# A change to a kernel

A Trainium2 kernel in Tile for eight cores. Each change is traced through the code before it is run; then its result is given, and at the end why.

## The inputs

From the reference program:

~~~python
kernel_name = 'mk_flamingo_gated_d1_seqx_r8_c3ecbb'
~~~

The reference program's inputs, by name, type and shape, before any split over the cores:

~~~text
x: bfloat16 [16, 256, 128]
ctx_512: bfloat16 [16, 64, 64]
g_xattn: bfloat16 [1]
g_ffn: bfloat16 [1]
L0_xattn_Wk: bfloat16 [128, 128]
L0_xattn_bk: bfloat16 [128]
L0_xattn_Wq: bfloat16 [128, 128]
L0_xattn_bq: bfloat16 [128]
L0_xattn_Wv: bfloat16 [128, 128]
L0_xattn_bv: bfloat16 [128]
L0_xattn_Wck: bfloat16 [64, 128]
L0_xattn_bck: bfloat16 [128]
L0_xattn_Wcq: bfloat16 [128, 128]
L0_xattn_bcq: bfloat16 [128]
L0_xattn_Wcv: bfloat16 [64, 128]
L0_xattn_bcv: bfloat16 [128]
L0_xattn_Wp: bfloat16 [128, 128]
L0_xattn_bp: bfloat16 [128]
L0_ffn_gate_w: bfloat16 [16, 128]
L0_ffn_w1: bfloat16 [16, 64, 128]
L0_ffn_w3: bfloat16 [16, 64, 128]
L0_ffn_w2: bfloat16 [16, 128, 64]
L0_ffn_sw1: bfloat16 [64, 128]
L0_ffn_sw3: bfloat16 [64, 128]
L0_ffn_sw2: bfloat16 [128, 64]
~~~

## The kernel

This version passes the check below.

~~~python
from contextlib import ExitStack
from concourse import mybir
from concourse.libnrt import CoreAddress
from concourse.replica_groups import get_dma_mask_from_physical, logical_to_physical_core_id
BF = mybir.dt.bfloat16
F32 = mybir.dt.float32
AF = mybir.ActivationFunctionType
OP = mybir.AluOpType
AX = mybir.AxisListType
ET = mybir.EngineType
SCALE = float(1.0 / 8.0 ** 0.5)
UNITS = [(0, 0), (0, 1), (1, 1), (1, 0)]
def input_shard_spec():
    eight = ("core_a", "core_b", "hbm")
    return {"x": (eight, None, None), "ctx_512": (eight, None, None)}
def kernel(tc, ins, outs):
    nc = tc.nc
    out = outs[0]
    X = {k.replace("L0_xattn_", "").replace("L0_ffn_", ""): v for k, v in ins.items()}
    with ExitStack() as es:
        man = es.enter_context(ExitStack())
        man.enter_context(tc.manual_schedule())
        cst = es.enter_context(tc.sbuf_pool(name="cst", bufs=1))
        wrk = es.enter_context(tc.sbuf_pool(name="wrk", bufs=2))
        pS = es.enter_context(tc.psum_pool(name="pS", bufs=2))
        pB = es.enter_context(tc.psum_pool(name="pB", bufs=1))
        def ct(shape, dt, name):
            return cst.tile(shape, dt, name=name, tag=name)
        def spair(dt=F32, n=512):
            return pS.tile([128, 2, n], dt, name="S", tag="S")
        def bank(dt=F32, n=512):
            return pB.tile([128, n], dt, name="bk", tag="bk", bufs=2)
        xp = ct([128, 2, 2, 128], BF, "xp")
        xv = X["x"][:, :, :].rearrange("b (w p) c -> p b w c", w=2)
        W = {n: ct([64 if n in ("Wck", "Wcv") else 128, 128], BF, "t" + n)
             for n in ("Wq", "Wk", "Wv", "Wcq", "Wck", "Wcv", "Wp")}
        ctxn = ct([128, 64], BF, "ctxn")
        bcol = ct([128, 4], BF, "bcol")
        gcol = ct([128, 2], BF, "gcol")
        brow2 = ct([1, 2, 128], BF, "brow2")
        bprow = ct([1, 128], BF, "bprow")
        gn = ct([16, 128], BF, "gn")
        w1n = ct([128, 9, 128], BF, "w1n")
        w3n = ct([128, 9, 128], BF, "w3n")
        w2n = ct([128, 17, 64], BF, "w2n")
        def ldw(q, n):
            q.dma_start(out=W[n][:], in_=X[n][:, :])
        nc.sync.dma_start(out=xp[:, 0], in_=xv[:, 0])
        nc.scalar.dma_start(out=ctxn[:], in_=X["ctx_512"][:, :, :].flatten_outer_dims())
        nc.sync.dma_start(out=xp[:, 1], in_=xv[:, 1])
        ldw(nc.scalar, "Wck")
        nc.scalar.preload_act_table_set("natural_log_exp_and_others")
        ldw(nc.sync, "Wk")
        ldw(nc.sync, "Wq")
        nc.sync.dma_start(out=brow2[:, 0, :], in_=X["bq"][:].unsqueeze(0))
        ldw(nc.sync, "Wcq")
        nc.sync.dma_start(out=brow2[:, 1, :], in_=X["bcq"][:].unsqueeze(0))
        ldw(nc.sync, "Wv")
        ldw(nc.sync, "Wcv")
        ldw(nc.sync, "Wp")
        nc.sync.dma_start(out=gcol[:, 0:1], in_=X["g_xattn"][:].unsqueeze(0).broadcast_to([128, 1]))
        nc.sync.dma_start(out=gcol[:, 1:2], in_=X["g_ffn"][:].unsqueeze(0).broadcast_to([128, 1]))
        for i, n in ((2, "bv"), (3, "bcv")):
            nc.sync.dma_start(out=bcol[:, i:i + 1], in_=X[n][:].unsqueeze(1))
        nc.sync.dma_start(out=bprow[:], in_=X["bp"][:].unsqueeze(0))
        nc.sync.dma_start(out=w3n[:, 0:8, :], in_=X["w3"][:, :, :].rearrange("e (q g) d -> (e q) g d", g=8))
        nc.sync.dma_start(out=w3n[0:64, 8, :], in_=X["sw3"][:, :])
        nc.sync.dma_start(out=gn[:], in_=X["gate_w"][:, :])
        nc.sync.dma_start(out=w1n[:, 0:8, :], in_=X["w1"][:, :, :].rearrange("e (q g) d -> (e q) g d", g=8))
        nc.sync.dma_start(out=w1n[0:64, 8, :], in_=X["sw1"][:, :])
        nc.sync.dma_start(out=w2n[:, 0:16, :], in_=X["w2"][:, :, :].rearrange("e d h -> d e h"))
        nc.sync.dma_start(out=w2n[:, 16, :], in_=X["sw2"][:, :])
        ident = ct([128, 128], BF, "ident")
        epst = ct([128, 2], F32, "epst")
        QQ = ct([128, 2, 4, 2, 256], BF, "QQ")
        VB = ct([128, 2, 4, 8, 18], BF, "VB")
        VC = ct([128, 2, 8, 18], BF, "VC")
        neg = ct([128, 2, 64], BF, "neg")
        ones1 = ct([1, 256], BF, "ones1")
        NP = 4
        P = [ct([128, 2, 512], BF, f"P{k}") for k in range(NP)]
        PC = [ct([128, 2, 512], BF, f"PC{k}") for k in range(2)]
        hm = ct([128, 4], F32, "hm")
        w2T = ct([128, 9, 128], BF, "w2T")
        nc.gpsimd.memset(ident[:], 1.0)
        nc.gpsimd.affine_select(out=ident[:], in_=ident[:], pattern=[[1, 128]], compare_op=OP.is_equal,
                                fill=0.0, base=0, channel_multiplier=-1)
        nc.vector.memset(epst[:, 0:1], 1e-5)
        nc.vector.memset(epst[:, 1:2], -0.5)
        nc.vector.memset(ones1[:], 1.0)
        nc.vector.memset(QQ[:, 0], 0.0)
        nc.gpsimd.memset(neg[:], 0.0)
        for h in range(2):
            o = neg[64 * h:64 * h + 64]
            nc.gpsimd.affine_select(out=o, in_=o, pattern=[[0, 2], [1, 64]], compare_op=OP.is_ge, fill=-1e30, base=0,
                                    channel_multiplier=-1)
        nc.gpsimd.memset(VB[:], 0.0)
        nc.gpsimd.memset(VC[:], 0.0)
        for h in range(2):
            sl = slice(64 * h, 64 * h + 64)
            nc.gpsimd.memset(VB[sl, :, :, :, 9 * h + 8:9 * h + 9], 1.0)
            nc.gpsimd.memset(VC[sl, :, :, 9 * h + 8:9 * h + 9], 1.0)
        for k in range(NP):
            nc.gpsimd.memset(P[k][:, :, 0:64], 0.0)
        nc.gpsimd.memset(QQ[:, 1], 0.0)
        nc.gpsimd.memset(w1n[64:128, 8, :], 0.0)
        nc.gpsimd.memset(w3n[64:128, 8, :], 0.0)
        nc.gpsimd.memset(w2T[64:128, 8, :], 0.0)
        def stats(mv, w, src, tag):
            st = wrk.tile([128, 6], F32, name="st" + tag, tag="st")
            nc.vector.bn_stats(out=st[:], in_=src)
            nc.vector.bn_aggr(out=mv[:, w, :], in_=st[:])
        def rstd_pool(rs, var):
            nc.vector.tensor_scalar(out=rs, in0=var, scalar1=1e-5, scalar2=None, op0=OP.add)
            nc.gpsimd.tensor_tensor(out=rs, in0=rs, in1=epst[:, 1:2].broadcast_to(list(rs.shape)), op=OP.pow)
        def norm(dst, src, mean, rs, eng=nc.vector):
            eng.tensor_scalar(out=dst, in0=src, scalar1=mean, scalar2=rs, op0=OP.subtract, op1=OP.mult)
        xn = ct([128, 2, 2, 128], BF, "xn")
        xnT = ct([128, 2, 256], BF, "xnT")
        ctxT = ct([64, 128], BF, "ctxT")
        kT = ct([128, 2, 256], BF, "kT")
        qT = wrk.tile([128, 512], BF, name="qT", tag="qT")
        KP = [ct([128, 2, 4, 2, 64], BF, f"KP{s}") for s in range(2)]
        KC = [ct([128, 2, 2, 64], BF, f"KC{s}") for s in range(2)]
        mvA = ct([128, 2, 2, 2], F32, "mvA")
        rsA = ct([128, 2, 2], F32, "rsA")
        def ln1_stats(b):
            for w in range(2):
                stats(mvA[:, b], w, xp[:, b, w, :], "a")
        def ln1_norm(b, eng):
            for w in range(2):
                norm(xn[:, b, w, :], xp[:, b, w, :], mvA[:, b, w, 0:1], rsA[:, b, w:w + 1], eng)
        def ln1_T(b):
            t = bank(BF, 1024)
            for w in range(2):
                nc.tensor.transpose(t[:, w * 128:w * 128 + 128], xn[:, b, w, :], ident[:])
            nc.vector.tensor_copy(xnT[:, b, :], t[:, 0:256])
        def kmask(b, s, eng):
            for h in range(2):
                eng.tensor_scalar(out=KP[s][:, b, :, h, :], in0=kT[:, b, :].rearrange("c (m k) -> c m k", k=64),
                                  scalar1=hm[:, 2 * s + h:2 * s + h + 1], scalar2=None, op0=OP.mult)
        def vproj(b):
            t = bank()
            for a in range(2):
                nc.tensor.matmul(t[:, a * 128:a * 128 + 128], lhsT=xnT[:, b, a * 128:a * 128 + 128], rhs=W["Wv"][:],
                                 start=True, stop=True)
            for h in range(2):
                for o in range(2):
                    src = t[64 * o:64 * o + 64, 0:256].rearrange("k (a p e d) -> k a p e d", a=2, e=2, d=8)[:, :, :, h, :]
                    dst = VB[64 * h:64 * h + 64, b].rearrange("k (a o) p e -> k a o p e", o=2)[:, :, o, :, 9 * h:9 * h + 8]
                    nc.vector.tensor_copy(dst, src)
        def vcproj():
            t = bank()
            nc.tensor.matmul(t[:, 0:128], lhsT=ctxT[:], rhs=W["Wcv"][:], start=True, stop=True)
            for h in range(2):
                for b in range(2):
                    src = t[64 * b:64 * b + 64, 0:128].rearrange("k (p e d) -> k p e d", e=2, d=8)[:, :, h, :]
                    nc.vector.tensor_copy(VC[64 * h:64 * h + 64, b, :, 9 * h:9 * h + 8], src)
        def qproj(b):
            t = bank()
            for j, n in enumerate(("Wq", "Wcq")):
                o = t[:, 256 * j:256 * j + 256]
                nc.tensor.matmul(o, lhsT=W[n][:], rhs=xnT[:, b, :], start=True, stop=False)
                nc.tensor.matmul(o, lhsT=brow2[:, j, :], rhs=ones1[:], start=False, stop=True)
            return t
        def qgroup(b, i):
            r = slice(32 * i, 32 * i + 32)
            return r, QQ[r, b, i].rearrange("p j q -> p (j q)")
        nctr = [0]
        class Item:
            pass
        def mk_item(u, kind, prs):
            it = Item()
            it.u, it.kind, it.prs = u, kind, prs
            return it
        def scores(it):
            b, qt = UNITS[it.u]
            q0 = 128 * qt
            S = it.S = spair()
            if it.kind == "C":
                it.P = PC[b]
                for pr in range(8):
                    i, s = pr // 2, pr % 2
                    nc.tensor.matmul(S[:, pr // 4, (pr % 4) * 128:(pr % 4) * 128 + 128],
                                     lhsT=KC[s][:, b].rearrange("c h k -> c (h k)"),
                                     rhs=QQ[:, b, i, 1, q0:q0 + 128], start=True, stop=True)
                nc.scalar.activation(out=it.P[:], in_=S[:], func=AF.Exp, scale=SCALE)
                return
            it.P = P[nctr[0] % NP]
            nctr[0] += 1
            if it.kind == "B":
                blocks = [(0, 64, 1, 64), (64, 128, 0, 0)]
                n = 320
            else:
                blocks = [(0, 64, 3, 192), (64, 128, 2, 128), (192, 128, 1, 128), (320, 128, 0, 128)]
                n = 448
            for x, pr in enumerate(it.prs):
                i, s = pr // 2, pr % 2
                for j, (c0, w, m, qa) in enumerate(blocks):
                    nc.tensor.matmul(S[:, x, c0:c0 + w], lhsT=KP[s][:, b, m].rearrange("c h k -> c (h k)"),
                                     rhs=QQ[:, b, i, 0, qa:qa + w], start=j == 0, stop=False, skip_group_check=True)
                if it.kind == "B":
                    nc.tensor.matmul(S[:, x, 192:320], lhsT=KC[s][:, b].rearrange("c h k -> c (h k)"),
                                     rhs=QQ[:, b, i, 1, q0:q0 + 128], start=False, stop=False, skip_group_check=True)
                nc.tensor.matmul(S[:, x, 0:128], lhsT=ident[:], rhs=neg[:].rearrange("p a q -> p (a q)"),
                                 start=False, stop=True, skip_group_check=True)
            nc.scalar.activation(out=it.P[:, :, 64:64 + n], in_=S[:, :, 0:n], func=AF.Exp, scale=SCALE)
        Yt = {}
        def pv(it):
            b, qt = UNITS[it.u]
            if it.u not in Yt:
                Yt[it.u] = pB.tile([128, 2, 8, 18], F32, name="Y", tag="Y", bufs=1)
            Y = Yt[it.u]
            Pk = it.P
            if it.kind == "C":
                for pr in range(8):
                    nc.tensor.matmul(Y[:, 1, pr, :], lhsT=Pk[:, pr // 4, (pr % 4) * 128:(pr % 4) * 128 + 128],
                                     rhs=VC[:, b, pr, :], start=True, stop=True)
                return
            ms = [1, 0] if it.kind == "B" else [3, 2, 1, 0]
            for x, pr in enumerate(it.prs):
                for j, m in enumerate(ms):
                    nc.tensor.matmul(Y[:, 0, pr, :], lhsT=Pk[:, x, 128 * j:128 * j + 128], rhs=VB[:, b, m, pr, :],
                                     start=j == 0, stop=j == len(ms) - 1)
                if it.kind == "B":
                    nc.tensor.matmul(Y[:, 1, pr, :], lhsT=Pk[:, x, 256:384], rhs=VC[:, b, pr, :], start=True, stop=True)
        tg = ct([128, 2], F32, "tg")
        Wps = ct([128, 128], BF, "Wps")
        brow = ct([1, 128], BF, "brow")
        bvc = ct([128, 1], BF, "bvc")
        w1T = ct([128, 9, 128], BF, "w1T")
        w3T = ct([128, 9, 128], BF, "w3T")
        gT = ct([128, 16], BF, "gT")
        def gates():
            nc.scalar.activation(out=tg[:], in_=gcol[:], func=AF.Exp, scale=2.0)
            nc.vector.tensor_scalar(out=tg[:], in0=tg[:], scalar1=1.0, scalar2=None, op0=OP.add)
            nc.vector.reciprocal(tg[:], tg[:])
            nc.vector.tensor_scalar(out=tg[:], in0=tg[:], scalar1=-2.0, scalar2=1.0, op0=OP.mult, op1=OP.add)
            nc.vector.tensor_scalar(out=Wps[:], in0=W["Wp"][:], scalar1=tg[:, 0:1], scalar2=None, op0=OP.mult)
            nc.vector.tensor_tensor(out=bvc[:], in0=bcol[:, 2:3], in1=bcol[:, 3:4], op=OP.add)
        def bias_row():
            t = bank()
            nc.tensor.matmul(t[0:1, 0:128], lhsT=bvc[:], rhs=Wps[:], start=True, stop=True)
            nc.vector.scalar_tensor_tensor(out=brow[:], in0=bprow[:], scalar=tg[0:1, 0:1], in1=t[0:1, 0:128],
                                           op0=OP.mult, op1=OP.add)
        def wT(src, dst, g0, n):
            t = bank(BF, 1024)
            for g in range(n):
                nc.tensor.transpose(t[:, g * 128:g * 128 + 128], src[:, g0 + g, :], ident[:])
            nc.vector.tensor_copy(dst[:, g0:g0 + n, :].rearrange("p g c -> p (g c)"), t[:, 0:n * 128])
        def gTprep():
            t = bank(BF, 1024)
            nc.tensor.transpose(t[:, 0:16], gn[:], ident[0:16, 0:16])
            nc.vector.tensor_copy(gT[:], t[:, 0:16])
        def w2prep(part):
            t = bank(BF, 1024)
            if part < 2:
                w2v = w2n[:, 0:16, :].rearrange("d e (q g) -> d g e q", g=8)
                for g in range(4):
                    nc.tensor.transpose(t[:, g * 128:g * 128 + 128], w2v[:, 4 * part + g, :, :], ident[:])
                nc.vector.tensor_scalar(out=w2T[:, 4 * part:4 * part + 4, :].rearrange("p g c -> p (g c)"),
                                        in0=t[:, 0:512], scalar1=tg[:, 1:2], scalar2=None, op0=OP.mult)
            else:
                nc.tensor.transpose(t[0:64, 0:128], w2n[:, 16, :], ident[:])
                nc.vector.tensor_scalar(out=w2T[0:64, 8, :], in0=t[0:64, 0:128], scalar1=tg[0:64, 1:2], scalar2=None,
                                        op0=OP.mult)
        x1 = pB.tile([128, 4, 128], F32, name="x1", tag="x1", bufs=1)
        res = ct([128, 4, 128], BF, "res")
        def chain(u, last):
            b, qt = UNITS[u]
            Y = Yt[u]
            rc = wrk.tile([128, 2, 16], F32, name="rc", tag="rc")
            yn = wrk.tile([128, 2, 128], BF, name="yn", tag="yn")
            yv = Y[:].rearrange("p s a (e d) -> p s (a e) d", d=9)
            nc.vector.reciprocal(rc[:], yv[:, :, :, 8])
            nc.vector.tensor_tensor(out=yn[:].rearrange("p s (h d) -> p s h d", d=8), in0=yv[:, :, :, 0:8],
                                    in1=rc[:].unsqueeze(3).broadcast_to([128, 2, 16, 8]), op=OP.mult)
            xo = x1[:, u, :]
            nc.tensor.matmul(xo, lhsT=ident[:], rhs=xp[:, b, qt, :], start=u == 0, stop=False, skip_group_check=True)
            nc.tensor.matmul(xo, lhsT=ones1[:, 0:128], rhs=brow[:], start=False, stop=False, skip_group_check=True)
            yield
            t = bank()
            for s in range(2):
                nc.tensor.matmul(t[:, 0:128], lhsT=yn[:, s, :], rhs=ident[:], start=s == 0, stop=s == 1)
            yT = wrk.tile([128, 128], BF, name="yT", tag="yT")
            nc.vector.tensor_copy(yT[:], t[:, 0:128])
            yield
            nc.tensor.matmul(xo, lhsT=yT[:], rhs=Wps[:], start=False, stop=False, skip_group_check=True)
            mv = wrk.tile([128, 1, 2], F32, name="mv", tag="mv")
            rs = wrk.tile([128, 1], F32, name="rs", tag="rs")
            stats(mv, 0, xo, "b")
            rstd_pool(rs[:], mv[:, 0, 1:2])
            x2 = wrk.tile([128, 128], BF, name="x2", tag="x2")
            norm(x2[:], xo, mv[:, 0, 0:1], rs[:])
            yield
            t = bank(BF, 1024)
            nc.tensor.transpose(t[:, 0:128], x2[:], ident[:])
            x2T = ct([128, 128], BF, f"x2T{u}")
            nc.vector.tensor_copy(x2T[:], t[:, 0:128])
            yield
            lg = bank()
            nc.tensor.matmul(lg[:, 0:16], lhsT=x2T[:], rhs=gT[:], start=True, stop=True)
            m8 = wrk.tile([128, 8], F32, name="m8", tag="m8")
            sh = wrk.tile([128, 16], F32, name="sh", tag="sh")
            ex = wrk.tile([128, 16], F32, name="ex", tag="ex")
            th = wrk.tile([128, 16], F32, name="th", tag="th")
            sm = wrk.tile([128, 1], F32, name="sm", tag="sm")
            nc.vector.max(out=m8[:], in_=lg[:, 0:16])
            nc.vector.tensor_scalar(out=sh[:], in0=lg[:, 0:16], scalar1=m8[:, 0:1], scalar2=None, op0=OP.subtract)
            if u < 2:
                nc.scalar.activation(out=ex[:], in_=sh[:], func=AF.Exp)
            else:
                den = wrk.tile([128, 16], F32, name="den", tag="den")
                nc.scalar.activation(out=ex[:], in_=sh[:], func=AF.Tanh, scale=0.5)
                nc.vector.tensor_scalar(out=den[:], in0=ex[:], scalar1=-1.0, scalar2=1.0, op0=OP.mult, op1=OP.add)
                nc.vector.reciprocal(den[:], den[:])
                nc.vector.scalar_tensor_tensor(out=ex[:], in0=ex[:], scalar=1.0, in1=den[:], op0=OP.add, op1=OP.mult)
            yield
            nc.vector.scalar_tensor_tensor(out=th[:], in0=lg[:, 0:16], scalar=m8[:, 3:4], in1=ex[:], op0=OP.is_ge,
                                           op1=OP.mult, accum_out=sm[:])
            nc.vector.reciprocal(sm[:], sm[:])
            cmb = wrk.tile([128, 16, 8], BF, name="cmb", tag="cmb")
            nc.vector.tensor_scalar(out=cmb[:], in0=th[:].unsqueeze(2).broadcast_to([128, 16, 8]), scalar1=sm[:],
                                    scalar2=None, op0=OP.mult)
            yield
            t = bank()
            nc.tensor.matmul(t[:, 0:128], lhsT=cmb[:].rearrange("p e r -> p (e r)"), rhs=ident[:], start=True, stop=True)
            cB = ct([128, 128], BF, f"cB{u}")
            nc.vector.tensor_copy(cB[:], t[:, 0:128])
            yield
            h3 = [bank(), bank()]
            uu = ct([128, 9, 128], BF, f"uu{u}")
            for k in range(2):
                for g in range(4):
                    nc.tensor.matmul(h3[k][:, g * 128:g * 128 + 128], lhsT=w3T[:, 4 * k + g, :], rhs=x2T[:],
                                     start=True, stop=True)
                nc.vector.tensor_tensor(out=uu[:, 4 * k:4 * k + 4, :], in0=h3[k][:].rearrange("p (g t) -> p g t", g=4),
                                        in1=cB[:].unsqueeze(1).broadcast_to([128, 4, 128]), op=OP.mult)
                if not last:
                    yield
            t = bank()
            nc.tensor.matmul(t[:, 0:128], lhsT=w3T[:, 8, :], rhs=x2T[:], start=True, stop=True)
            nc.vector.tensor_copy(uu[:, 8, :], t[:, 0:128])
            done[u] = (x2T, uu)
            yield
        done = {}
        sil = {}
        def moe_h1(u):
            x2T, uu = done[u]
            S = spair()
            for g in range(8):
                nc.tensor.matmul(S[:, g // 4, (g % 4) * 128:(g % 4) * 128 + 128], lhsT=w1T[:, g, :], rhs=x2T[:],
                                 start=True, stop=True)
            t = bank()
            nc.tensor.matmul(t[:, 0:128], lhsT=w1T[:, 8, :], rhs=x2T[:], start=True, stop=True)
            sl = wrk.tile([128, 9, 128], BF, name="sil", tag="sil")
            nc.scalar.activation(out=sl[:, 0:8, :].rearrange("p (b g) c -> p b (g c)", b=2), in_=S[:], func=AF.Silu)
            nc.scalar.activation(out=sl[:, 8, :], in_=t[:, 0:128], func=AF.Silu)
            sil[u] = sl
        def moe_out(u, eng):
            x2T, uu = done[u]
            act = wrk.tile([128, 9, 128], BF, name="act", tag="act")
            for g0, n in ((0, 4), (4, 5)):
                eng.tensor_tensor(out=act[:, g0:g0 + n, :], in0=uu[:, g0:g0 + n, :], in1=sil[u][:, g0:g0 + n, :],
                                  op=OP.mult)
                for g in range(g0, g0 + n):
                    nc.tensor.matmul(x1[:, u, :], lhsT=act[:, g, :], rhs=w2T[:, g, :], start=False, stop=g == 8,
                                     skip_group_check=True)
            nc.vector.tensor_copy(res[:, u, :], x1[:, u, :])
        ev0 = ct([128, 8, 3, 128], BF, "ev0")
        ev1 = ct([128, 8, 128], BF, "ev1")
        items = []
        for u, (b, qt) in enumerate(UNITS):
            if qt == 0:
                items += [mk_item(u, "B", prs) for prs in ((0, 2), (4, 6), (1, 3), (5, 7))]
            else:
                items += [mk_item(u, "C", ())] + [mk_item(u, "A", (2 * k, 2 * k + 1)) for k in range(4)]
        t = bank(BF, 1024)
        nc.tensor.transpose(t[0:64, 0:128], ctxn[:], ident[:])
        ln1_stats(0)
        nc.scalar.activation(out=rsA[:, 0], in_=mvA[:, 0, :, 1], func=AF.Ln, bias=epst[:, 0:1])
        nc.scalar.activation(out=rsA[:, 0], in_=rsA[:, 0], func=AF.Exp, scale=-0.5)
        nc.vector.tensor_copy(ctxT[:], t[0:64, 0:128])
        nc.vector.reduce_sum(
            out=hm[:], in_=ident[:].rearrange("p (i j d) -> p j i d", j=4, d=8), axis=AX.XY)
        ln1_norm(0, nc.vector)
        ln1_stats(1)
        rstd_pool(rsA[:, 1], mvA[:, 1, :, 1])
        ln1_norm(1, nc.gpsimd)
        tkc = bank()
        nc.tensor.matmul(tkc[:, 0:128], lhsT=W["Wck"][:], rhs=ctxT[:], start=True, stop=True)
        for s in range(2):
            for h in range(2):
                nc.scalar.activation(out=KC[s][:, :, h, :], in_=tkc[:, 0:128].rearrange("c (b k) -> c b k", k=64),
                                     func=AF.Copy, scale=hm[:, 2 * s + h:2 * s + h + 1])
        ln1_T(0)
        tk = bank()
        nc.tensor.matmul(tk[:, 0:256], lhsT=W["Wk"][:], rhs=xnT[:, 0, :], start=True, stop=True)
        tq = qproj(0)
        def kdirect(s, h, eng):
            dst = KP[s][:, 0, :, h, :]
            src = tk[:, 0:256].rearrange("c (m k) -> c m k", k=64)
            sc = hm[:, 2 * s + h:2 * s + h + 1]
            if eng is nc.scalar:
                nc.scalar.activation(out=dst, in_=src, func=AF.Copy, scale=sc)
            else:
                eng.tensor_scalar(out=dst, in0=src, scalar1=sc, scalar2=None, op0=OP.mult)
        for s in range(2):
            for h in range(2):
                kdirect(s, h, nc.scalar)
        nc.vector.tensor_copy(qT[:], tq[:])
        for i in range(4):
            r, dst = qgroup(0, i)
            nc.vector.tensor_copy(dst, qT[r, :])
        man.close()
        def kproj1():
            t = bank()
            nc.tensor.matmul(t[:, 0:256], lhsT=W["Wk"][:], rhs=xnT[:, 1, :], start=True, stop=True)
            nc.vector.tensor_copy(kT[:, 1, :], t[:, 0:256])
            kmask(1, 0, nc.vector)
            kmask(1, 1, nc.gpsimd)
        def qproj1():
            t = qproj(1)
            qT = wrk.tile([128, 512], BF, name="qT", tag="qT")
            nc.vector.tensor_copy(qT[:], t[:])
            for i in range(4):
                r, dst = qgroup(1, i)
                (nc.vector if i < 2 else nc.gpsimd).tensor_copy(dst, qT[r, :])
        fill = {
            1: [lambda: vproj(0), vcproj],
            2: [lambda: ln1_T(1)],
            3: [kproj1],
            4: [qproj1, gates],
            5: [bias_row],
            6: [gTprep, lambda: vproj(1)],
            7: [lambda: wT(w3n, w3T, 0, 4)],
            8: [lambda: wT(w3n, w3T, 4, 5)],
            9: [],
            10: [lambda: wT(w1n, w1T, 0, 4)],
            12: [lambda: wT(w1n, w1T, 4, 5)],
            14: [lambda: w2prep(0)],
            15: [lambda: w2prep(1)],
            16: [lambda: w2prep(2)],
        }
        chains = []
        tail_start = len(items)
        with tc.collective(replica_groups=[list(range(8))], shared_outs=[ev0[:], ev1[:]], sems=2) as cc:
            for k, it in enumerate(items):
                scores(it)
                if k >= 2:
                    pv(items[k - 2])
                for c in chains:
                    next(c, None)
                for f in fill.get(k, []):
                    f()
                if k - 2 in (3, 8, 13):
                    c = chain({3: 0, 8: 1, 13: 2}[k - 2], False)
                    next(c)
                    chains.append(c)
            pv(items[-2])
            pv(items[-1])
            c3 = chain(3, True)
            next(c3)
            c1, c2 = chains[1], chains[2]
            moe_h1(0)
            next(c3)
            next(c1, None)
            next(c2, None)
            next(c3)
            next(c1, None)
            next(c2, None)
            moe_out(0, nc.gpsimd)
            next(c3)
            next(c1, None)
            next(c2, None)
            next(c1, None)
            next(c2, None)
            next(c3)
            moe_h1(1)
            next(c2, None)
            next(c3)
            moe_out(1, nc.gpsimd)
            next(c2, None)
            for _ in c2:
                pass
            next(c3)
            moe_h1(2)
            for _ in c3:
                pass
            moe_out(2, nc.gpsimd)
            moe_h1(3)
            ov = out[:, :, :].rearrange("(r b) (w p) c -> p b w r c", b=2, w=2)
            def send(idx):
                src = (res[:, 0:3, :], res[:, 3, :])[idx]
                dst = (ev0, ev1)[idx]
                for arm in tc.SwitchCoreId([ET.Pool, ET.SP]):
                    r = arm.logical % 8
                    base = arm.logical - r
                    ph = [logical_to_physical_core_id(base + k, arm.node_id_4) for k in range(8)]
                    if r != 0:
                        tgt = CoreAddress.from_physical(ph[0])
                        cc.remote_dma(dst[:, r], src, remote_sem=cc.sems[idx],
                                      pid=tgt.pnc, routing_id=tgt.rid,
                                      dma_engine_mask=get_dma_mask_from_physical(ph[r], ph[0]))
                    else:
                        for x, u in enumerate(((0, 1, 2), (3,))[idx]):
                            b, qt = UNITS[u]
                            nc.sync.dma_start(out=ov[:, b, qt, 0], in_=res[:, u, :])
                        if idx == 0:
                            cc.wait_entry_barrier(synchronizes=[ev0[:], ev1[:]])
                        tot = sum(bin(get_dma_mask_from_physical(ph[k], ph[0])).count("1") for k in range(1, 8))
                        cc.wait_inc(cc.sems[idx], tot, acquire=[dst[:]])
                        for x, u in enumerate(((0, 1, 2), (3,))[idx]):
                            b, qt = UNITS[u]
                            src1 = ev0[:, 1:8, x, :] if idx == 0 else ev1[:, 1:8, :]
                            nc.sync.dma_start(out=ov[:, b, qt, 1:8], in_=src1)
            send(0)
            moe_out(3, nc.vector)
            send(1)
~~~

## The check

Each version is built for the chip and then run in the instruction-level simulator with its race detector on. The run must end, and the outputs must be finite and agree with the reference within bounds. A version can fail by a data race, a semaphore race, a deadlock, NaN or inf, wrong values, a read of memory that it has not written, or a refusal by the build. The simulator fills memory that was never written with NaN and refuses most reads of bytes that still belong to an earlier tile. Tile gives a tile its slot at its first write; tiles of one tag take their slots in the order in which the code first writes them, while other ready work may be reordered; a deadlock over slots is found when the kernel is built. The race detector takes semaphore waits and drains, with what follows from them, as order. Queue order serves between TensorE's matmuls and transposes, except in the row-tile case below; on another engine it does not order a compute instruction's write after an earlier compute instruction's read, whatever the distance. It also counts as data races, when nothing orders them, two engines on one PSUM bank and 32-partition quadrant, reads included; two matmuls from different row tiles of one tiling mode into one bank and quadrant; and two Pool instructions in which different Q7 cores both read or both write the same 16 partitions, the cores being counted from each operand's start partition. A wait on an engine's compute instruction covers its earlier compute instructions. Most reads of SBUF or PSUM bytes last written under another tensor's name are refused, padding included.

## Change 1, to the kernel above

~~~diff
--- before.py
+++ after.py
@@ -71,7 +71,7 @@
         nc.sync.dma_start(out=w2n[:, 0:16, :], in_=X["w2"][:, :, :].rearrange("e d h -> d e h"))
         nc.sync.dma_start(out=w2n[:, 16, :], in_=X["sw2"][:, :])
         ident = ct([128, 128], BF, "ident")
-        epst = ct([128, 2], F32, "epst")
+        epst = ct([128, 3], F32, "epst")
         QQ = ct([128, 2, 4, 2, 256], BF, "QQ")
         VB = ct([128, 2, 4, 8, 18], BF, "VB")
         VC = ct([128, 2, 8, 18], BF, "VC")
@@ -87,6 +87,7 @@
                                 fill=0.0, base=0, channel_multiplier=-1)
         nc.vector.memset(epst[:, 0:1], 1e-5)
         nc.vector.memset(epst[:, 1:2], -0.5)
+        nc.vector.memset(epst[:, 2:3], -1.0)
         nc.vector.memset(ones1[:], 1.0)
         nc.vector.memset(QQ[:, 0], 0.0)
         nc.gpsimd.memset(neg[:], 0.0)
@@ -106,6 +107,9 @@
         nc.gpsimd.memset(w1n[64:128, 8, :], 0.0)
         nc.gpsimd.memset(w3n[64:128, 8, :], 0.0)
         nc.gpsimd.memset(w2T[64:128, 8, :], 0.0)
+        plan = []
+        def at(t, f):
+            plan.append((t, len(plan), f))
         def stats(mv, w, src, tag):
             st = wrk.tile([128, 6], F32, name="st" + tag, tag="st")
             nc.vector.bn_stats(out=st[:], in_=src)
@@ -233,11 +237,11 @@
         gT = ct([128, 16], BF, "gT")
         def gates():
             nc.scalar.activation(out=tg[:], in_=gcol[:], func=AF.Exp, scale=2.0)
-            nc.vector.tensor_scalar(out=tg[:], in0=tg[:], scalar1=1.0, scalar2=None, op0=OP.add)
-            nc.vector.reciprocal(tg[:], tg[:])
-            nc.vector.tensor_scalar(out=tg[:], in0=tg[:], scalar1=-2.0, scalar2=1.0, op0=OP.mult, op1=OP.add)
-            nc.vector.tensor_scalar(out=Wps[:], in0=W["Wp"][:], scalar1=tg[:, 0:1], scalar2=None, op0=OP.mult)
-            nc.vector.tensor_tensor(out=bvc[:], in0=bcol[:, 2:3], in1=bcol[:, 3:4], op=OP.add)
+            nc.gpsimd.tensor_scalar(out=tg[:], in0=tg[:], scalar1=1.0, scalar2=None, op0=OP.add)
+            nc.gpsimd.tensor_tensor(out=tg[:], in0=tg[:], in1=epst[:, 2:3].broadcast_to([128, 2]), op=OP.pow)
+            nc.gpsimd.tensor_scalar(out=tg[:], in0=tg[:], scalar1=-2.0, scalar2=1.0, op0=OP.mult, op1=OP.add)
+            nc.gpsimd.tensor_scalar(out=Wps[:], in0=W["Wp"][:], scalar1=tg[:, 0:1], scalar2=None, op0=OP.mult)
+            nc.gpsimd.tensor_tensor(out=bvc[:], in0=bcol[:, 2:3], in1=bcol[:, 3:4], op=OP.add)
         def bias_row():
             t = bank()
             nc.tensor.matmul(t[0:1, 0:128], lhsT=bvc[:], rhs=Wps[:], start=True, stop=True)
@@ -266,107 +270,121 @@
                                         op0=OP.mult)
         x1 = pB.tile([128, 4, 128], F32, name="x1", tag="x1", bufs=1)
         res = ct([128, 4, 128], BF, "res")
-        def chain(u, last):
-            b, qt = UNITS[u]
-            Y = Yt[u]
-            rc = wrk.tile([128, 2, 16], F32, name="rc", tag="rc")
-            yn = wrk.tile([128, 2, 128], BF, name="yn", tag="yn")
-            yv = Y[:].rearrange("p s a (e d) -> p s (a e) d", d=9)
-            nc.vector.reciprocal(rc[:], yv[:, :, :, 8])
-            nc.vector.tensor_tensor(out=yn[:].rearrange("p s (h d) -> p s h d", d=8), in0=yv[:, :, :, 0:8],
-                                    in1=rc[:].unsqueeze(3).broadcast_to([128, 2, 16, 8]), op=OP.mult)
-            xo = x1[:, u, :]
-            nc.tensor.matmul(xo, lhsT=ident[:], rhs=xp[:, b, qt, :], start=u == 0, stop=False, skip_group_check=True)
-            nc.tensor.matmul(xo, lhsT=ones1[:, 0:128], rhs=brow[:], start=False, stop=False, skip_group_check=True)
-            yield
-            t = bank()
-            for s in range(2):
-                nc.tensor.matmul(t[:, 0:128], lhsT=yn[:, s, :], rhs=ident[:], start=s == 0, stop=s == 1)
-            yT = wrk.tile([128, 128], BF, name="yT", tag="yT")
-            nc.vector.tensor_copy(yT[:], t[:, 0:128])
-            yield
-            nc.tensor.matmul(xo, lhsT=yT[:], rhs=Wps[:], start=False, stop=False, skip_group_check=True)
-            mv = wrk.tile([128, 1, 2], F32, name="mv", tag="mv")
-            rs = wrk.tile([128, 1], F32, name="rs", tag="rs")
-            stats(mv, 0, xo, "b")
-            rstd_pool(rs[:], mv[:, 0, 1:2])
-            x2 = wrk.tile([128, 128], BF, name="x2", tag="x2")
-            norm(x2[:], xo, mv[:, 0, 0:1], rs[:])
-            yield
-            t = bank(BF, 1024)
-            nc.tensor.transpose(t[:, 0:128], x2[:], ident[:])
-            x2T = ct([128, 128], BF, f"x2T{u}")
-            nc.vector.tensor_copy(x2T[:], t[:, 0:128])
-            yield
-            lg = bank()
-            nc.tensor.matmul(lg[:, 0:16], lhsT=x2T[:], rhs=gT[:], start=True, stop=True)
-            m8 = wrk.tile([128, 8], F32, name="m8", tag="m8")
-            sh = wrk.tile([128, 16], F32, name="sh", tag="sh")
-            ex = wrk.tile([128, 16], F32, name="ex", tag="ex")
-            th = wrk.tile([128, 16], F32, name="th", tag="th")
-            sm = wrk.tile([128, 1], F32, name="sm", tag="sm")
-            nc.vector.max(out=m8[:], in_=lg[:, 0:16])
-            nc.vector.tensor_scalar(out=sh[:], in0=lg[:, 0:16], scalar1=m8[:, 0:1], scalar2=None, op0=OP.subtract)
-            if u < 2:
-                nc.scalar.activation(out=ex[:], in_=sh[:], func=AF.Exp)
-            else:
-                den = wrk.tile([128, 16], F32, name="den", tag="den")
-                nc.scalar.activation(out=ex[:], in_=sh[:], func=AF.Tanh, scale=0.5)
-                nc.vector.tensor_scalar(out=den[:], in0=ex[:], scalar1=-1.0, scalar2=1.0, op0=OP.mult, op1=OP.add)
-                nc.vector.reciprocal(den[:], den[:])
-                nc.vector.scalar_tensor_tensor(out=ex[:], in0=ex[:], scalar=1.0, in1=den[:], op0=OP.add, op1=OP.mult)
-            yield
-            nc.vector.scalar_tensor_tensor(out=th[:], in0=lg[:, 0:16], scalar=m8[:, 3:4], in1=ex[:], op0=OP.is_ge,
-                                           op1=OP.mult, accum_out=sm[:])
-            nc.vector.reciprocal(sm[:], sm[:])
-            cmb = wrk.tile([128, 16, 8], BF, name="cmb", tag="cmb")
-            nc.vector.tensor_scalar(out=cmb[:], in0=th[:].unsqueeze(2).broadcast_to([128, 16, 8]), scalar1=sm[:],
-                                    scalar2=None, op0=OP.mult)
-            yield
-            t = bank()
-            nc.tensor.matmul(t[:, 0:128], lhsT=cmb[:].rearrange("p e r -> p (e r)"), rhs=ident[:], start=True, stop=True)
-            cB = ct([128, 128], BF, f"cB{u}")
-            nc.vector.tensor_copy(cB[:], t[:, 0:128])
-            yield
-            h3 = [bank(), bank()]
-            uu = ct([128, 9, 128], BF, f"uu{u}")
-            for k in range(2):
-                for g in range(4):
-                    nc.tensor.matmul(h3[k][:, g * 128:g * 128 + 128], lhsT=w3T[:, 4 * k + g, :], rhs=x2T[:],
-                                     start=True, stop=True)
-                nc.vector.tensor_tensor(out=uu[:, 4 * k:4 * k + 4, :], in0=h3[k][:].rearrange("p (g t) -> p g t", g=4),
-                                        in1=cB[:].unsqueeze(1).broadcast_to([128, 4, 128]), op=OP.mult)
-                if not last:
-                    yield
-            t = bank()
-            nc.tensor.matmul(t[:, 0:128], lhsT=w3T[:, 8, :], rhs=x2T[:], start=True, stop=True)
-            nc.vector.tensor_copy(uu[:, 8, :], t[:, 0:128])
-            done[u] = (x2T, uu)
-            yield
+        def evac(dst, src, eng):
+            (eng.copy if eng is nc.scalar else eng.tensor_copy)(dst, src)
         done = {}
         sil = {}
-        def moe_h1(u):
+        def chain(u, t0, off, tanh, ev):
+            b, qt = UNITS[u]
+            xo = x1[:, u, :]
+            T = {}
+            def s0():
+                Y = Yt[u]
+                rc = wrk.tile([128, 2, 16], F32, name="rc", tag="rc")
+                yn = T["yn"] = wrk.tile([128, 2, 128], BF, name="yn", tag="yn")
+                yv = Y[:].rearrange("p s a (e d) -> p s (a e) d", d=9)
+                nc.vector.reciprocal(rc[:], yv[:, :, :, 8])
+                nc.vector.tensor_tensor(out=yn[:].rearrange("p s (h d) -> p s h d", d=8), in0=yv[:, :, :, 0:8],
+                                        in1=rc[:].unsqueeze(3).broadcast_to([128, 2, 16, 8]), op=OP.mult)
+            def s1():
+                t = bank()
+                for s in range(2):
+                    nc.tensor.matmul(t[:, 0:128], lhsT=T["yn"][:, s, :], rhs=ident[:], start=s == 0, stop=s == 1)
+                T["yT"] = wrk.tile([128, 128], BF, name="yT", tag="yT")
+                evac(T["yT"][:], t[:, 0:128], ev)
+            def s2():
+                nc.tensor.matmul(xo, lhsT=ident[:], rhs=xp[:, b, qt, :], start=u == 0, stop=False, skip_group_check=True)
+                nc.tensor.matmul(xo, lhsT=ones1[:, 0:128], rhs=brow[:], start=False, stop=False, skip_group_check=True)
+                nc.tensor.matmul(xo, lhsT=T["yT"][:], rhs=Wps[:], start=False, stop=False, skip_group_check=True)
+                mv = T["mv"] = wrk.tile([128, 1, 2], F32, name="mv", tag="mv")
+                rs = T["rs"] = wrk.tile([128, 1], F32, name="rs", tag="rs")
+                stats(mv, 0, xo, "b")
+                rstd_pool(rs[:], mv[:, 0, 1:2])
+            def s3():
+                T["x2"] = wrk.tile([128, 128], BF, name="x2", tag="x2")
+                norm(T["x2"][:], xo, T["mv"][:, 0, 0:1], T["rs"][:])
+            def s4():
+                t = bank(BF, 1024)
+                nc.tensor.transpose(t[:, 0:128], T["x2"][:], ident[:])
+                T["x2T"] = ct([128, 128], BF, f"x2T{u}")
+                evac(T["x2T"][:], t[:, 0:128], ev)
+                done[u] = [T["x2T"], ct([128, 9, 128], BF, f"uu{u}")]
+            def s5():
+                lg = bank()
+                nc.tensor.matmul(lg[:, 0:16], lhsT=T["x2T"][:], rhs=gT[:], start=True, stop=True)
+                lgs = T["lgs"] = wrk.tile([128, 16], F32, name="lgs", tag="lgs")
+                m8 = T["m8"] = wrk.tile([128, 8], F32, name="m8", tag="m8")
+                sh = wrk.tile([128, 16], F32, name="sh", tag="sh")
+                ex = T["ex"] = wrk.tile([128, 16], F32, name="ex", tag="ex")
+                nc.vector.tensor_copy(lgs[:], lg[:, 0:16])
+                nc.vector.max(out=m8[:], in_=lgs[:])
+                nc.vector.tensor_scalar(out=sh[:], in0=lgs[:], scalar1=m8[:, 0:1], scalar2=None, op0=OP.subtract)
+                if tanh:
+                    nc.scalar.activation(out=ex[:], in_=sh[:], func=AF.Tanh, scale=0.5)
+                else:
+                    nc.scalar.activation(out=ex[:], in_=sh[:], func=AF.Exp)
+            def s6():
+                th = wrk.tile([128, 16], F32, name="th", tag="th")
+                sm = wrk.tile([128, 1], F32, name="sm", tag="sm")
+                ex = T["ex"]
+                if tanh:
+                    den = wrk.tile([128, 16], F32, name="den", tag="den")
+                    nc.vector.tensor_scalar(out=den[:], in0=ex[:], scalar1=-1.0, scalar2=1.0, op0=OP.mult, op1=OP.add)
+                    nc.vector.reciprocal(den[:], den[:])
+                    nc.vector.scalar_tensor_tensor(out=ex[:], in0=ex[:], scalar=1.0, in1=den[:], op0=OP.add, op1=OP.mult)
+                nc.vector.scalar_tensor_tensor(out=th[:], in0=T["lgs"][:], scalar=T["m8"][:, 3:4], in1=ex[:], op0=OP.is_ge,
+                                               op1=OP.mult, accum_out=sm[:])
+                nc.vector.reciprocal(sm[:], sm[:])
+                cmb = T["cmb"] = wrk.tile([128, 16, 8], BF, name="cmb", tag="cmb")
+                nc.vector.tensor_scalar(out=cmb[:], in0=th[:].unsqueeze(2).broadcast_to([128, 16, 8]), scalar1=sm[:],
+                                        scalar2=None, op0=OP.mult)
+            def s7():
+                t = bank()
+                nc.tensor.matmul(t[:, 0:128], lhsT=T["cmb"][:].rearrange("p e r -> p (e r)"), rhs=ident[:],
+                                 start=True, stop=True)
+                T["cB"] = wrk.tile([128, 128], BF, name="cB", tag="cB")
+                evac(T["cB"][:], t[:, 0:128], ev)
+            def s8(k):
+                uu = done[u][1]
+                h3 = bank()
+                for g in range(4):
+                    nc.tensor.matmul(h3[:, g * 128:g * 128 + 128], lhsT=w3T[:, 4 * k + g, :], rhs=T["x2T"][:],
+                                     start=True, stop=True)
+                nc.vector.tensor_tensor(out=uu[:, 4 * k:4 * k + 4, :], in0=h3[:].rearrange("p (g t) -> p g t", g=4),
+                                        in1=T["cB"][:].unsqueeze(1).broadcast_to([128, 4, 128]), op=OP.mult)
+            def s9():
+                t = bank()
+                nc.tensor.matmul(t[:, 0:128], lhsT=w3T[:, 8, :], rhs=T["x2T"][:], start=True, stop=True)
+                evac(done[u][1][:, 8, :], t[:, 0:128], ev)
+            for o, f in zip(off, (s0, s1, s2, s3, s4, s5, s6, s7, lambda: s8(0), lambda: s8(1), s9)):
+                at(t0 + o, f)
+        def moe_h1(u, part):
             x2T, uu = done[u]
-            S = spair()
-            for g in range(8):
-                nc.tensor.matmul(S[:, g // 4, (g % 4) * 128:(g % 4) * 128 + 128], lhsT=w1T[:, g, :], rhs=x2T[:],
-                                 start=True, stop=True)
-            t = bank()
-            nc.tensor.matmul(t[:, 0:128], lhsT=w1T[:, 8, :], rhs=x2T[:], start=True, stop=True)
-            sl = wrk.tile([128, 9, 128], BF, name="sil", tag="sil")
-            nc.scalar.activation(out=sl[:, 0:8, :].rearrange("p (b g) c -> p b (g c)", b=2), in_=S[:], func=AF.Silu)
-            nc.scalar.activation(out=sl[:, 8, :], in_=t[:, 0:128], func=AF.Silu)
-            sil[u] = sl
-        def moe_out(u, eng):
-            x2T, uu = done[u]
-            act = wrk.tile([128, 9, 128], BF, name="act", tag="act")
-            for g0, n in ((0, 4), (4, 5)):
-                eng.tensor_tensor(out=act[:, g0:g0 + n, :], in0=uu[:, g0:g0 + n, :], in1=sil[u][:, g0:g0 + n, :],
-                                  op=OP.mult)
-                for g in range(g0, g0 + n):
-                    nc.tensor.matmul(x1[:, u, :], lhsT=act[:, g, :], rhs=w2T[:, g, :], start=False, stop=g == 8,
-                                     skip_group_check=True)
-            nc.vector.tensor_copy(res[:, u, :], x1[:, u, :])
+            if u not in sil:
+                sil[u] = ct([128, 9, 128], BF, f"sil{u}")
+            sl = sil[u]
+            if part == 0:
+                S = spair()
+                for g in range(8):
+                    nc.tensor.matmul(S[:, g // 4, (g % 4) * 128:(g % 4) * 128 + 128], lhsT=w1T[:, g, :], rhs=x2T[:],
+                                     start=True, stop=True)
+                nc.scalar.activation(out=sl[:, 0:8, :].rearrange("p (b g) c -> p b (g c)", b=2), in_=S[:], func=AF.Silu)
+            else:
+                t = bank()
+                nc.tensor.matmul(t[:, 0:128], lhsT=w1T[:, 8, :], rhs=x2T[:], start=True, stop=True)
+                nc.scalar.activation(out=sl[:, 8, :], in_=t[:, 0:128], func=AF.Silu)
+        acts = {}
+        def moe_act(u, part, eng):
+            if u not in acts:
+                acts[u] = ct([128, 9, 128], BF, f"act{u}")
+            g0, n = ((0, 4), (4, 5))[part]
+            eng.tensor_tensor(out=acts[u][:, g0:g0 + n, :], in0=done[u][1][:, g0:g0 + n, :], in1=sil[u][:, g0:g0 + n, :],
+                              op=OP.mult)
+        def moe_w2(u, part):
+            g0, n = ((0, 4), (4, 5))[part]
+            for g in range(g0, g0 + n):
+                nc.tensor.matmul(x1[:, u, :], lhsT=acts[u][:, g, :], rhs=w2T[:, g, :], start=False, stop=g == 8,
+                                 skip_group_check=True)
         ev0 = ct([128, 8, 3, 128], BF, "ev0")
         ev1 = ct([128, 8, 128], BF, "ev1")
         items = []
@@ -412,7 +430,6 @@
         for i in range(4):
             r, dst = qgroup(0, i)
             nc.vector.tensor_copy(dst, qT[r, :])
-        man.close()
         def kproj1():
             t = bank()
             nc.tensor.matmul(t[:, 0:256], lhsT=W["Wk"][:], rhs=xnT[:, 1, :], start=True, stop=True)
@@ -426,69 +443,66 @@
             for i in range(4):
                 r, dst = qgroup(1, i)
                 (nc.vector if i < 2 else nc.gpsimd).tensor_copy(dst, qT[r, :])
-        fill = {
-            1: [lambda: vproj(0), vcproj],
-            2: [lambda: ln1_T(1)],
-            3: [kproj1],
-            4: [qproj1, gates],
-            5: [bias_row],
-            6: [gTprep, lambda: vproj(1)],
-            7: [lambda: wT(w3n, w3T, 0, 4)],
-            8: [lambda: wT(w3n, w3T, 4, 5)],
-            9: [],
-            10: [lambda: wT(w1n, w1T, 0, 4)],
-            12: [lambda: wT(w1n, w1T, 4, 5)],
-            14: [lambda: w2prep(0)],
-            15: [lambda: w2prep(1)],
-            16: [lambda: w2prep(2)],
-        }
-        chains = []
-        tail_start = len(items)
+        dur = {"A": 0.8, "B": 0.59, "C": 0.91}
+        a = [7.2]
+        for it in items:
+            a.append(a[-1] + dur[it.kind])
+        n = len(items)
+        for k, it in enumerate(items):
+            at(a[k - 1] if k else 6.3, lambda it=it: scores(it))
+            at(a[k + 1] + 0.15, lambda it=it: pv(it))
+        end = a[n]
+        at(7.3, lambda: vproj(0))
+        at(7.6, vcproj)
+        at(7.9, lambda: ln1_T(1))
+        at(8.8, kproj1)
+        at(8.9, gates)
+        at(10.4, qproj1)
+        at(11.2, bias_row)
+        at(11.9, lambda: vproj(1))
+        at(12.7, gTprep)
+        at(12.8, lambda: wT(w3n, w3T, 0, 4))
+        at(13.3, lambda: wT(w3n, w3T, 4, 5))
+        at(14.9, lambda: wT(w1n, w1T, 0, 4))
+        at(15.3, lambda: wT(w1n, w1T, 4, 5))
+        at(17.2, lambda: w2prep(0))
+        at(17.8, lambda: w2prep(1))
+        at(18.6, lambda: w2prep(2))
+        slow = (0, 1.0, 1.7, 3.0, 3.6, 4.1, 5.3, 6.0, 6.5, 7.2, 7.8)
+        fast = (0, 0.65, 1.15, 2.5, 2.9, 3.3, 4.1, 5.15, 5.5, 6.1, 6.6)
+        chain(0, a[4] + 0.4, slow, False, nc.vector)
+        chain(1, a[9] + 0.4, slow, False, nc.vector)
+        chain(2, a[14] + 0.4, (0, 0.9, 1.5, 2.6, 3.2, 3.6, 4.4, 5.0, 5.6, 6.3, 6.9), True, nc.vector)
+        chain(3, end + 0.4, fast, True, nc.vector)
+        at(end + 0.3, lambda: moe_h1(0, 0))
+        at(end + 0.35, lambda: moe_h1(0, 1))
+        at(end + 2.3, lambda: moe_h1(1, 0))
+        at(end + 2.4, lambda: moe_h1(1, 1))
+        at(end + 3.65, lambda: moe_h1(2, 0))
+        at(end + 3.7, lambda: moe_h1(2, 1))
+        at(end + 4.9, lambda: moe_h1(3, 0))
+        at(end + 5.0, lambda: moe_h1(3, 1))
+        at(end + 2.9, lambda: moe_act(0, 0, nc.gpsimd))
+        at(end + 3.5, lambda: moe_act(0, 1, nc.gpsimd))
+        at(end + 4.6, lambda: moe_act(1, 0, nc.gpsimd))
+        at(end + 4.7, lambda: moe_act(1, 1, nc.vector))
+        at(end + 5.3, lambda: moe_act(2, 0, nc.vector))
+        at(end + 5.35, lambda: moe_act(2, 1, nc.gpsimd))
+        at(end + 4.5, lambda: moe_w2(0, 0))
+        at(end + 5.9, lambda: moe_w2(0, 1))
+        at(end + 6.0, lambda: moe_w2(1, 1))
+        at(end + 6.2, lambda: moe_w2(1, 0))
+        at(end + 6.3, lambda: moe_w2(2, 0))
+        at(end + 7.4, lambda: moe_w2(2, 1))
+        for u, o in ((0, 6.0), (1, 6.3), (2, 7.5)):
+            at(end + o, lambda u=u: nc.scalar.copy(res[:, u, :], x1[:, u, :]))
+        at(end + 7.0, lambda: moe_act(3, 0, nc.vector))
+        at(end + 7.05, lambda: moe_act(3, 1, nc.vector))
+        at(end + 7.45, lambda: moe_w2(3, 0))
+        at(end + 7.46, lambda: moe_w2(3, 1))
         with tc.collective(replica_groups=[list(range(8))], shared_outs=[ev0[:], ev1[:]], sems=2) as cc:
-            for k, it in enumerate(items):
-                scores(it)
-                if k >= 2:
-                    pv(items[k - 2])
-                for c in chains:
-                    next(c, None)
-                for f in fill.get(k, []):
-                    f()
-                if k - 2 in (3, 8, 13):
-                    c = chain({3: 0, 8: 1, 13: 2}[k - 2], False)
-                    next(c)
-                    chains.append(c)
-            pv(items[-2])
-            pv(items[-1])
-            c3 = chain(3, True)
-            next(c3)
-            c1, c2 = chains[1], chains[2]
-            moe_h1(0)
-            next(c3)
-            next(c1, None)
-            next(c2, None)
-            next(c3)
-            next(c1, None)
-            next(c2, None)
-            moe_out(0, nc.gpsimd)
-            next(c3)
-            next(c1, None)
-            next(c2, None)
-            next(c1, None)
-            next(c2, None)
-            next(c3)
-            moe_h1(1)
-            next(c2, None)
-            next(c3)
-            moe_out(1, nc.gpsimd)
-            next(c2, None)
-            for _ in c2:
-                pass
-            next(c3)
-            moe_h1(2)
-            for _ in c3:
-                pass
-            moe_out(2, nc.gpsimd)
-            moe_h1(3)
+            for _, _, f in sorted(plan, key=lambda e: e[:2]):
+                f()
             ov = out[:, :, :].rearrange("(r b) (w p) c -> p b w r c", b=2, w=2)
             def send(idx):
                 src = (res[:, 0:3, :], res[:, 3, :])[idx]
@@ -515,5 +529,5 @@
                             src1 = ev0[:, 1:8, x, :] if idx == 0 else ev1[:, 1:8, :]
                             nc.sync.dma_start(out=ov[:, b, qt, 1:8], in_=src1)
             send(0)
-            moe_out(3, nc.vector)
+            nc.vector.tensor_copy(res[:, 3, :], x1[:, 3, :])
             send(1)
~~~

### Trace

1. The diff, in order.
- `epst` grows to `[128, 3]`; column 2 is memset to -1.0 on VectorE.
- `plan` and `at` collect closures keyed by time.
- `gates` moves its arithmetic to Pool, with `pow` in place of the reciprocal.
- `chain` becomes closures s0 to s9. New wrk tags are `lgs` and `cB`; `x2T{u}` and `uu{u}` stay in `cst`.
- `moe_h1`, `moe_act` and `moe_w2` are split by part; `sil{u}` and `act{u}` become single `cst` tiles.
- `man.close()` goes, so the manual schedule lasts until `es` ends.
- `fill` and the generator loop give way to `sorted(plan, key=lambda e: e[:2])`.
- The final copy of `res[:, 3, :]` is written inline.

2. Item times. `UNITS` gives B×4, C+A×4, C+A×4, B×4, so n = 18. `a[0]`=7.2, `a[4]`=9.56, `a[5]`=10.47, `a[9]`=13.67, `a[10]`=14.58, `a[14]`=17.78 and `end`=20.14. `scores` run at 6.3, 7.2, 7.79 and so on; `pv(0)` is at 7.94 and `pv(17)` at 20.29. Every `pv(k)` follows its `scores(k)`.

3. Does any closure read something that the plan emits later?
- `vproj(0)` 7.3 and `vcproj` 7.6 come before `pv(0)` 7.94.
- For batch 1, `ln1_T(1)` 7.9, `kproj1` 8.8, `qproj1` 10.4 and `vproj(1)` 11.9 precede `scores(9)` at `a[8]`=12.87.
- `gates` 8.9 and `bias_row` 11.2 precede chain 0's s2 at 9.96+1.7=11.66, which reads `brow` and `Wps`.
- `gTprep` 12.7 precedes s5 at 14.06; `w3T` at 12.8 and 13.3 precedes s8 at 16.46.
- `w1T` at 14.9 and 15.3 precedes `moe_h1(0, 0)` at 20.44; `w2T`, by 18.6, precedes the first `moe_w2` at 24.64.
No inversion here.

4. Chains against Y, whose tag has one buffer. Chain 0 starts at 9.96, after `pv(3)` at 9.71 and before unit 1's first write at 10.62. Chain 1's s0 is at 14.07, between 13.82 and 14.73. Chain 2's is at 18.18, between 17.93 and 18.52. Chain 3's is at 20.54, after 20.29. Each Y is read before its slot passes on, so this order makes no slot cycle.

5. Wrk tags, two slots each, now in fixed order: can a third tile be first written before the last read of the first?
- `mv` and `rs` live s2 to s3: 15.77–17.07, 19.68–20.78, 21.69–23.04.
- `lgs`, `m8` and `ex` live s5 to s6: 18.17–19.37, 21.78–22.58, 23.84–24.64.
- `cB` lives s7 to the second s8: 20.07–21.27, 23.18–24.48, 25.69–26.64.
- `yn`, `yT`, `x2` and `cmb` live over one stage gap and overlap at most once.
`bk` tiles live inside a single closure, apart from the prologue's `tk` and `tq`, which fill exactly two slots and are both consumed before the plan starts. No deadlock over slots follows.

6. S and P rings. `S` has two slots and each is consumed in its own closure by the activation. `P[nctr[0] % NP]` is reused after four A/B items; `scores(k+4)` at `a[k+3]` comes after `pv(k)` at `a[k+1]+0.15`. A C item between only widens the gap. The columns read in `P` are 0:64 from the memset and 64:64+n from Exp: 384 for B, 512 for A, all written.

7. MoE inputs. `done[u]` is set in s4: 13.56, 17.67, 21.38, 23.44. `moe_h1` runs at 20.44, 22.44, 23.79 and 25.04, each after its chain. `moe_act(1, 0)` is at 24.74, chain 1's s9 at 21.87. `moe_act(2, 0)` is at 25.44, chain 2's s9 at 25.08. For unit 3, s9 is `(end+0.4)+6.6`, nearly a tie with `moe_act(3, 0)` at `end+7.0`; that act reads groups 0 to 3 and s9 writes group 8, so either order serves. Part 1 is at `end+7.05`, after both.

8. The accumulation in `x1`. Only chain 0's first matmul has `start=u == 0`, at 11.66, and the other units' s2 follow at 15.77, 19.68 and 21.69. The Trainium skill's PSUM page states that a first-flag matmul clears the written bits of the whole bank over its quadrants, and that later matmuls overwrite where the bit is clear and add where set. Other units' columns are thus overwritten first and then added to.
Is `moe_w2(1, 1)` at 6.0, with `stop=g == 8`, followed by `moe_w2(1, 0)` at 6.2 a fault? The same page says the last-flag has no observable effect; `skip_group_check=True` is on each. The sum is complete before the copy at 6.3. Unit 0 copies at 6.0 after 5.9, and unit 2 at 7.5 after 7.4. Unit 3's matmuls at 7.45 and 7.46 precede the inline copy.

9. The new Pool code. All operands of the Pool instructions in `gates` are SBUF: `tg`, `epst`, `W["Wp"]`, `bcol`, `Wps`, `bvc`. `pow` with a broadcast operand is the form of `rstd_pool`. Column 2:3 of `epst` is written by its own memset under that name. The formula gives 1-2/(1+e^{2g}), the former value. Every operand begins at partition 0 and spans 128, so each core keeps its partitions from one instruction to the next, and the semaphores are Tile's.

10. Pool instructions at another start: `qproj1` copies `QQ[64:96]` and `QQ[96:128]` on Pool over bytes the full-height `memset(QQ[:, 1], 0.0)` wrote from other cores. What orders them? The copy waits on VectorE's `qT` copy, that on the `qproj` matmuls, those on `xnT[:, 1]`, and that on the PE transposes of `xn`, which wait on Pool's `ln1_norm(1, nc.gpsimd)`. That norm comes after the memset on Pool, and a wait on it covers earlier ones. The chain stays whole in the new order.

11. `nc.scalar.copy(res[:, u, :], x1[:, u, :])` reads PSUM on ScalarE, which the PSUM page allows, and writes SBUF. PE and ScalarE then share the x1 bank; Tile serializes same-bank pairs of two engines. `lgs` is fully written before `max` reads it. In the tanh form `sh` is at most 0, so `den` stays at least 1 and no division by zero arises.

12. The longer manual scope. It is entered before the pools and now encloses them and the collective. `send(0)` needs `res` 0 to 2, all emitted earlier; `send(1)` needs `res` 3, copied on VectorE, which is not among `ET.Pool, ET.SP`. No Pool compute follows `send(0)`, so core 0's waits hold up nothing that peers need. How the builder treats a collective inside a manual schedule is not printed.

13. Space: `sil{u}` and `act{u}` add a few KiB per partition, small against the limit.

14. Weighing: no fault was found on any schedule. The riskiest new access is the split and reordered accumulation into `x1` under a fixed order, closed by the single `start=u == 0` at 11.66 and by each copy following both parts. The remaining doubt is the manual schedule around the collective. The forecast is a pass.

Verdict before the run: it passes the check (chance of passing: 75 in 100).

### Result

The version passed the check.

## Why change 1 passed

A near version read memory that it had not written, or went out of bounds:

~~~text
concourse.bass_interp.WorkerFailure: Worker process crashed during simulation: 1 (exit code 1), 2 (exit code 1), 3 (exit code 1), 4 (exit code 1), 5 (exit code 1), 6 (exit code 1), 7 (exit code 1), 8 (exit code 1)
Worker 1 raised RuntimeError: Attempt to read data for sbuf tensor brow_206 (id: 51) accessed memory that's uninitialized
(The other workers' errors are in this exception's `raised`, and on stderr.)
~~~

From that version to this one:

~~~diff
--- before.py
+++ after.py
@@ -291,9 +291,9 @@
                 for s in range(2):
                     nc.tensor.matmul(t[:, 0:128], lhsT=T["yn"][:, s, :], rhs=ident[:], start=s == 0, stop=s == 1)
-                nc.tensor.matmul(xo, lhsT=ident[:], rhs=xp[:, b, qt, :], start=u == 0, stop=False, skip_group_check=True)
-                nc.tensor.matmul(xo, lhsT=ones1[:, 0:128], rhs=brow[:], start=False, stop=False, skip_group_check=True)
                 T["yT"] = wrk.tile([128, 128], BF, name="yT", tag="yT")
                 evac(T["yT"][:], t[:, 0:128], ev)
             def s2():
+                nc.tensor.matmul(xo, lhsT=ident[:], rhs=xp[:, b, qt, :], start=u == 0, stop=False, skip_group_check=True)
+                nc.tensor.matmul(xo, lhsT=ones1[:, 0:128], rhs=brow[:], start=False, stop=False, skip_group_check=True)
                 nc.tensor.matmul(xo, lhsT=T["yT"][:], rhs=Wps[:], start=False, stop=False, skip_group_check=True)
                 mv = T["mv"] = wrk.tile([128, 1, 2], F32, name="mv", tag="mv")
~~~

The weakest spot is the first read of `brow`. Only `bias_row` writes it, and the first reader is chain 0's `rhs=brow[:]`. Closures are traced in the order of `sorted(plan, key=lambda e: e[:2])`, so here the plan times of the closures that hold the write and the read decide whether the write is traced before the read.

`a[4]` is 7.2 + 4 × 0.59 = 9.56, and chain 0 starts at 9.96. With `slow`, s1 falls at 10.96 and s2 at 11.66. `at(11.2, bias_row)` lies between them. The passing version keeps the `brow` matmul in s2, 0.46 after the write.

The near version had the same two seed matmuls in s1, 0.24 before `bias_row`. No earlier writer existed for the read to wait on, so it took bytes never written. The message names `brow_206` as uninitialized. It does not name the instruction; by the plan the reader is chain 0's s1, the only use before `bias_row`, since chains 1 to 3 reach s1 at 15.07, 19.08 and 21.19.

The rule comes from the check and the message: for most reads, a matmul's read of `brow` included, each byte must be written before its first read. In the starting kernel the same matmul stood in the chain's first stage. It was protected because `fill[5]` ran `bias_row` at k = 5, just before the loop created chain 0 at `k - 2` = 3.

On a chip. No chip run of this version is shown, and a pass in the simulator leaves that open.

The trace in hindsight. Step 3 decided it: it sets `bias_row` at 11.2 against s2 at 9.96+1.7=11.66, the pair the near version reversed. Step 14 then named the `x1` accumulation as riskiest instead; no run printed here tests that ranking.

Step 13 is false: "add a few KiB". `sil{u}` and `act{u}` take 8 × 2304 = 18432 bytes per partition, or 9216 net once the two-slot wrk tags `sil` and `act` go. It still fits.

The other recounted times agree. Two phrases of the trace are too wide. Step 7's "each after its chain" holds for each s4 but not for every whole chain: `moe_h1(2, 0)` at 23.79 and `moe_h1(3, 0)` at 25.04 come before their chains' s9 at 25.08 and 27.14, harmlessly, since `moe_h1` computes only from `x2T` and `w1T`. Step 5 passes over the prologue's `t` and `tkc`, which are also `bk` tiles outside any closure; their reads are written before the next use of their slots. Step 12 rested on builder behaviour that is not printed; the pass settles that a collective inside the manual schedule builds and runs in the simulator.

To carry over. When a fixed stage order is replaced by closures sorted on hand-written times, compute for each tile the time of each writer and of the earliest reader of the bytes it writes, and recheck when a read moves to another stage.
